# A change to a kernel

A Trainium2 kernel in raw Bass. Each change is traced through the code before it is run; then its result is given, and at the end why.

## The inputs

From the reference program:

~~~python
kernel_name = 'mk_hybrid_d1_jaxref_r8_4f3e2b'
~~~

The reference program's inputs, by name, type and shape:

~~~text
L0_attn_a_x: float32 [2, 1024, 128]
L0_attn_a_Wq1: float32 [128, 128]
L0_attn_a_Wq2: float32 [128, 128]
L0_attn_a_Wk1: float32 [128, 128]
L0_attn_a_Wk2: float32 [128, 128]
L0_attn_a_Wv: float32 [128, 256]
L0_attn_a_Wc: float32 [256, 128]
L0_attn_a_lq1: float32 [16, 8]
L0_attn_a_lk1: float32 [16, 8]
L0_attn_a_lq2: float32 [16, 8]
L0_attn_a_lk2: float32 [16, 8]
L0_attn_b_Wq: float32 [128, 1024]
L0_attn_b_Wk: float32 [128, 1024]
L0_attn_b_Wv: float32 [128, 1024]
L0_attn_b_Wo: float32 [1024, 128]
L0_attn_b_Wa: float32 [128, 16]
L0_attn_b_ba: float32 [16]
L0_ffn_router_w: float32 [8, 128]
L0_ffn_w_gate: float32 [8, 128, 512]
L0_ffn_w_up: float32 [8, 128, 512]
L0_ffn_w_down: float32 [8, 512, 128]
~~~

## The kernel

This version passes the check below. Parts that the changes do not touch are left out, as marked.

~~~python
import math
from contextlib import ExitStack
import concourse.bass as bass
from concourse import mybir
F32 = mybir.dt.float32
BF16 = mybir.dt.bfloat16
U32 = mybir.dt.uint32
ALU = mybir.AluOpType
ACT = mybir.ActivationFunctionType
AX = mybir.AxisListType
P = 128
LAMBDA_INIT = 0.8 - 0.6 * math.exp(-0.3 * (2 - 1))
LN_EPS = 1e-5
NEG = -1e30
class Chain:
    def __init__(self, eng, sem, base=0):
        self.eng, self.sem, self.n, self.base = eng, sem, 0, base
    def link(self, ins):
        self.n += 1
        ins.then_inc(self.sem, 1)
        self.eng.wait_ge(self.sem, self.base + self.n)
def from_(t, lo):
    return not isinstance(t, int) or t >= lo
# ... lines 24 to 30 left out
def layer_norm(nc, tag, X, XN, XNT, ident, NT, x_loaded=None):
    with ExitStack() as ctx:
# ... lines 33 to 43 left out
        tp_free = nc.alloc_semaphore(f"{tag}_tp_free")
# ... lines 45 to 79 left out
def diff_attention(nc, X, W3, ident, identb, io, scratch, load_next):
    NB, NTOK, D, H, HS = 2, 1024, 128, 16, 8
    NT = NB * NTOK // P
    KB = NTOK // P
    G = NB * H // 2
    U = 4
    VW = 32
# ... lines 87 to 92 left out
    with ExitStack() as ctx:
        def sb(name, shape, dt=F32):
            return ctx.enter_context(nc.sbuf_tensor(name, shape, dt))
        def sem(name):
# ... lines 97 to 100 left out
        with ExitStack() as c2:
            XNT = c2.enter_context(nc.sbuf_tensor("a_XNT", [P, NT * P], F32))
            W = c2.enter_context(nc.sbuf_tensor("a_W", [P, 4, P], F32))
            WV = c2.enter_context(nc.sbuf_tensor("a_WV", [P, 2 * P], F32))
# ... lines 105 to 204 left out
        with ExitStack() as c2:
            def s2(name):
                return nc.alloc_semaphore(name)
            NQ = 3
            half = NQ * U * NTOK // 2
            QS, KS = (W3[:, i * half:(i + 1) * half].bitcast(BF16).rearrange("p (s u n) -> p s u n", s=NQ, u=U)
# ... lines 211 to 225 left out
            s2_done, exp_done, mask_done, pv_done, pv_free, m_part = map(
# ... lines 227 to 240 left out
            with nc.Block() as block:
# ... lines 242 to 271 left out
                def _(pe):
# ... lines 273 to 302 left out
                    def step(g, s, next_loads):
# ... lines 304 to 339 left out
                def _(pool):
                    nc.gpsimd.memset(maskb[:], 0.0).then_inc(pool_init, 1)
                    pool.wait_ge(pool_init, 1)
                    nc.gpsimd.affine_select(out=maskb[:], in_=maskb[:], compare_op=ALU.is_ge, fill=NEG, base=0,
                                            pattern=[[-1, P]], channel_multiplier=1).then_inc(const_s, 1)
                    with pool.Fori(0, G) as g:
                        for i in sorted(diag_at):
                            pool.wait_ge(exp_done, g * N2 + (i + 1))
                            nc.gpsimd.tensor_tensor(gate[:, diag_at[i]:diag_at[i] + 1], ident[:, 0:1], ident[:, 0:1], ALU.add)
                            nc.gpsimd.affine_select(out=PB[:, i % NPB, 0:P], in_=PB[:, i % NPB, 0:P],
                                                    compare_op=ALU.is_ge, fill=0.0, base=0, pattern=[[1, P]],
                                                    channel_multiplier=-1).then_inc(mask_done, 1)
# ... lines 352 to 374 left out
        with ExitStack() as c2:
            def sb2(name, shape, dt=F32):
                return c2.enter_context(nc.sbuf_tensor(name, shape, dt))
# ... lines 378 to 381 left out
            rd = sb2("rd", [P, 16, 2, 2])
# ... lines 383 to 388 left out
            wc_loaded, tp_done, tp_free, c_step, var_ready, sd_ready, yn_ready, yt_done, ynt_ready, oc_done, x_added = map(
# ... lines 390 to 464 left out
class Router:
    E, TOPK, FF = 8, 2, 512
    NT = 16
    SLOTS = NT * TOPK + E - 1
def load_experts(nc, sp, W3, io, loaded):
    E, FF = Router.E, Router.FF
# ... lines 471 to 476 left out
def moe(nc, tag, X, W3, ident, io, scratch, experts_loaded):
    E, FF, NT, SLOTS = Router.E, Router.FF, Router.NT, Router.SLOTS
# ... lines 479 to 483 left out
    with ExitStack() as ctx:
        def sb(name, shape, dt=F32):
            return ctx.enter_context(nc.sbuf_tensor(f"{tag}_{name}", shape, dt))
        def sem(name):
# ... lines 488 to 491 left out
        with ExitStack() as c2:
            def sb2(name, shape, dt=F32):
                return c2.enter_context(nc.sbuf_tensor(f"{tag}_{name}", shape, dt))
# ... lines 495 to 514 left out
            tiles, ends, base = (sb2(k, [P, E]) for k in ("tiles", "ends", "base"))
# ... lines 516 to 522 left out
            with nc.Block() as block:
# ... lines 524 to 528 left out
                def _(pool):
# ... lines 530 to 538 left out
                    nc.gpsimd.affine_select(out=tri[:], in_=tri[:], compare_op=ALU.is_gt, fill=0.0, base=0,
                                            pattern=[[1, P]], channel_multiplier=-1).then_inc(const_r, 1)
# ... lines 541 to 618 left out
        with ExitStack() as c2:
            def sb2(name, shape, dt=F32):
                return c2.enter_context(nc.sbuf_tensor(f"{tag}_{name}", shape, dt))
# ... lines 622 to 639 left out
            with nc.Block() as block:
# ... lines 641 to 657 left out
                def _(pe):
# ... lines 659 to 693 left out
                    def step(s, b):
# ... lines 695 to 754 left out
        with ExitStack() as c2:
# ... lines 756 to 758 left out
            with nc.Block() as block:
# ... lines 760 to 767 left out
                def _(dve):
                    for q in range(4):
                        dve.wait_ge(gathered[q], 16 * 8)
                        for k in range(2):
                            if k:
                                dve.wait_ge(added, 4 * (2 * q + 1))
# ... lines 774 to 780 stand in the diff
    EPS, SHIFT = 1e-6, 2.0
    with ExitStack() as ctx:
        def sb(name, shape, dt=F32):
            return ctx.enter_context(nc.sbuf_tensor("d_" + name, shape, dt))
        def sem(name):
            return nc.alloc_semaphore("d_" + name)
        XNT = sb("XNT", [P, NT * P])
        WQ, WK, WV = (sb(n, [P, H * DH]) for n in ("WQ", "WK", "WV"))
        WO = sb("WO", [P, HP, D])
# ... lines 790 to 798 stand in the diff
        wb_loaded = sem("w_loaded")
        with ExitStack() as c2:
            XN = c2.enter_context(nc.sbuf_tensor("d_XN", [P, NT, P], F32))
            with nc.Block() as blk:
                @blk.sync
                def _(sp):
                    for w, n in ((WA, "Wa"), (WK, "Wk"), (WV, "Wv"), (WQ, "Wq")):
                        sp.dma_start(w[:], io[n]).then_inc(wb_loaded, 16)
                    sp.dma_start(ba[:], io["ba"].partition_broadcast(P)).then_inc(wb_loaded, 16)
                    sp.dma_start(WO[:], io["Wo"].rearrange("(k p) d -> p k d", p=P)).then_inc(wb_loaded, 16)
            layer_norm(nc, "d_ln", X, XN, XNT, ident, NT)
        with ExitStack() as c2:
            zz, mz, ez, lz = (c2.enter_context(nc.sbuf_tensor("d_" + n, [P, NT, H], F32)) for n in ("zz", "mz", "ez", "lz"))
# ... lines 812 to 821 stand in the diff
                    nc.gpsimd.memset(ones[:], 1.0).then_inc(const_d, 1)
                    nc.gpsimd.memset(triu[:], 1.0).then_inc(const_d, 1)
# ... lines 824 to 835 stand in the diff
                    for t in range(NT):
                        last = nc.tensor.matmul(ZP[:, t * H:(t + 1) * H], XNT[:, t * P:(t + 1) * P], WA[:],
                                                start=True, stop=True)
                    last.then_inc(z_done, 1)
                    pe.wait_ge(const_d, 7)
                    pe.wait_ge(la_ready, 1)
# ... lines 842 to 847 stand in the diff
                    nc.scalar.activation(ez[:], mz[:], ACT.Exp).then_inc(ez_ready, 1)
                    act.wait_ge(ez1_ready, 1)
                    nc.scalar.activation(lz[:], ez[:], ACT.Ln).then_inc(lz_ready, 1)
                    act.wait_ge(l_ready, 1)
                    nc.scalar.activation(eL[:], L[:], ACT.Exp).then_inc(e_ready, 1)
                    act.wait_ge(rem_ready, 1)
                    nc.scalar.activation(wk[:], rem[:], ACT.Exp).then_inc(e_ready, 1)
                    tp = TP[:, 0:NT * H].rearrange("p (t k h) -> p t k h", t=NT, h=2)
# ... lines 856 to 861 stand in the diff
                    dve.wait_ge(z_done, 1)
                    zp = ZP[:, 0:NT * H].rearrange("p (t h) -> p t h", h=H)
                    chain.link(nc.vector.tensor_tensor(zz[:], zp, ba[:].unsqueeze(1).to_broadcast([P, NT, H]), ALU.add))
                    chain.link(nc.vector.tensor_scalar_add(zz[:], zz[:], SHIFT))
                    nc.vector.scalar_tensor_tensor(out=mz[:], in0=zz[:], scalar=-1.0, in1=zz[:], op0=ALU.mult,
                                                   op1=ALU.min).then_inc(mz_ready, 1)
                    dve.wait_ge(ez_ready, 1)
                    nc.vector.tensor_scalar_add(ez[:], ez[:], 1.0).then_inc(ez1_ready, 1)
                    dve.wait_ge(lz_ready, 1)
                    nc.vector.scalar_tensor_tensor(out=la[:], in0=zz[:], scalar=0.0, in1=lz[:], op0=ALU.min,
                                                   op1=ALU.subtract).then_inc(la_ready, 1)
                    dve.wait_ge(l_done, 1)
                    nc.vector.tensor_copy(L[:].rearrange("p t h -> p (t h)"), LP[:, 0:NT * H]).then_inc(l_ready, 1)
# ... lines 875 to 898 stand in the diff
        def psum(name, shape):
            return ctx.enter_context(nc.psum_tensor("d_" + name, shape, F32))
# ... lines 901 to 985 stand in the diff
                        hp = 2 * i + j
# ... lines 987 to 992 stand in the diff
                        last = nc.tensor.matmul(OI[:, j * VW:(j + 1) * VW], WB[:, i % 2, j, :], V1[:, b, h, :],
                                                start=True, stop=True)
                    last.then_inc(intra_done, 1)
                def state(t, b, c):
                    if c == 0:
# ... lines 998 to 1052 stand in the diff
                    act.wait_ge(proj_done, n * 6 + (j + 1))
                    if from_(n, 1):
                        act.wait_ge(elu_done, n * 4 + (k - 3))
                    nc.scalar.activation(enegs[:, k], PA[:, j % 2], ACT.Relu, scale=-1.0).then_inc(neg_done, 1)
                    act.wait_ge(neg_done, n * 4 + (k + 1))
                    nc.scalar.activation(etmp[:, k], enegs[:, k], ACT.Exp, scale=-1.0).then_inc(exp_done, 1)
                def v_copy(n, b, c):
# ... lines 1060 to 1065 stand in the diff
                    act.wait_ge(kt_done, n * 2 + (c + 1))
                    if from_(n, 2):
                        act.wait_ge(at_done, (n - 1) * 4)
                    for h in range(2):
                        q = slice(64 * h, 64 * h + 64)
                        last = nc.scalar.activation(KTZ[q, b, 4 * c:4 * c + 4, h, :], TR[q], ACT.Copy)
                    last.then_inc(kt_copied, 1)
                def yt_copy(t, c):
                    act.wait_ge(yt_done, t * 2 + (c + 1))
# ... lines 1075 to 1114 stand in the diff
                step(NT - 1, (NT - 1) % 2, last=True)
                yt_copy(NT - 1, 0)
                yt_copy(NT - 1, 1)
            @block.gpsimd
            def _(pool):
# ... lines 1120 to 1180 stand in the diff
                    dve.wait_ge(exp_done, n * 4 + (k + 1))
                    nc.vector.scalar_tensor_tensor(out=dst, in0=PA[:, j % 2], scalar=0.0, in1=etmp[:, k], op0=ALU.max,
                                                   op1=ALU.add).then_inc(elu_done, 1)
                def elu_keys(n, b):
                    if from_(n, 2):
                        dve.wait_ge(kt_done, (n - 1) * 2)
                        dve.wait_ge(ks_done, n - 1)
                    for c in range(2):
                        elu(n, c, c, Kn[:, b, c * 512:(c + 1) * 512])
                def elu_queries(n, b):
                    if from_(n, 2):
# ... lines 1192 to 1227 stand in the diff
                        last = nc.vector.tensor_tensor(S[q, 4 * c:4 * c + 4, h, :],
                                                       SU[q, 0:4 * VW].rearrange("p (k v) -> p k v", v=VW),
                                                       SD[q, 4 * c:4 * c + 4, h, :], ALU.add)
                    last.then_inc(supd_done, 1)
                def add_out(t):
                    dve.wait_ge(wo_done, t + 1)
                    xs = X[:, bass.ds(t, 1), :].rearrange("p o d -> p (o d)")
                    nc.vector.tensor_tensor(xs, xs, SU[:, 0:D], ALU.add).then_inc(x_added, 1)
# ... lines 1236 to 1272 stand in the diff
    with ExitStack() as ctx:
        X = ctx.enter_context(nc.sbuf_tensor("X", [P, NT, P], F32))
        W3 = ctx.enter_context(nc.sbuf_tensor("W3", [P, 3 * Router.E * Router.FF], F32))
        experts_loaded = ctx.enter_context(nc.semaphore("experts_loaded"))
        zeros_stored = ctx.enter_context(nc.semaphore("zeros_stored"))
        ident = ctx.enter_context(nc.sbuf_tensor("ident", [P, P], F32))
        identb = ctx.enter_context(nc.sbuf_tensor("identb", [P, P], BF16))
        zeros_ready = ctx.enter_context(nc.semaphore("zeros_ready"))
        ident_zero = ctx.enter_context(nc.semaphore("ident_zero"))
        out_stored = ctx.enter_context(nc.semaphore("out_stored"))
        scratch = {"qk": nc.dram_tensor("qk_parts", [2, 3, 16, 2, 2, 8, 1024], BF16, kind="Internal"),
                   "xs": nc.dram_tensor("xs_rows", [Router.SLOTS * P, P], F32, kind="Internal"),
                   "ys": nc.dram_tensor("ys_rows", [Router.SLOTS * P, P], F32, kind="Internal")}
        with nc.Block() as block:
            @block.gpsimd
            def _(pool):
# ... lines 1289 to 1291 left out
                for m in (ident, identb):
                    nc.gpsimd.affine_select(out=m[:], in_=m[:], compare_op=ALU.not_equal, fill=1.0, base=0,
                                            pattern=[[-1, P]], channel_multiplier=1).then_inc(ident_zero, 1)
# ... lines 1295 to 1304 left out
        f = {n[len("L0_ffn_"):]: ap for n, ap in io.items() if n.startswith("L0_ffn_")}
        with nc.cleanup_on_exit():
            diff_attention(nc, X, W3, ident, identb, a, scratch,
                           lambda sp: load_experts(nc, sp, W3, f, experts_loaded))
        if upto != "attn_a":
            with nc.cleanup_on_exit():
                moe(nc, "m1", X, W3, ident, f, scratch, experts_loaded)
# ... lines 1312 to 1318 stand in the diff
        with nc.Block() as block:
            @block.sync
            def _(sp):
                sp.dma_start(out.rearrange("b (t p) d -> p (b t) d", p=P), X[:]).then_inc(out_stored, 16)
                sp.wait_ge(out_stored, 16)
_INS = ["L0_attn_a_x", "L0_attn_a_Wq1", "L0_attn_a_Wq2", "L0_attn_a_Wk1", "L0_attn_a_Wk2", "L0_attn_a_Wv", "L0_attn_a_Wc",
# ... lines 1325 to 1327 left out
def kernel(**inputs):
# ... lines 1329 to 1332 left out
    arrays, io = {}, {}
    for name in _INS:
        a = _np.ascontiguousarray(inputs[name])
        arrays[f"in_{name}"] = a
        io[name] = nc.dram_tensor(f"in_{name}", a.shape, mybir.dt.from_np(a.dtype), kind="ExternalInput").ap()
# ... lines 1338 to 1341 left out
~~~

## The check

Each version is built for the chip and then run in the instruction-level simulator with its race detector on. The run must end, and the outputs must be finite and agree with the reference within bounds. A version can fail by a data race, a semaphore race, a deadlock, NaN or inf, wrong values, a read of memory that it has not written, or a refusal by the build. The simulator fills memory that was never written with NaN and refuses most reads of bytes that still belong to an earlier tile. The race detector takes semaphore waits and drains, with what follows from them, as order. Queue order serves between TensorE's matmuls and transposes, except in the row-tile case below; on another engine it does not order a compute instruction's write after an earlier compute instruction's read, whatever the distance. It also counts as data races, when nothing orders them, two engines on one PSUM bank and 32-partition quadrant, reads included; two matmuls from different row tiles of one tiling mode into one bank and quadrant; and two Pool instructions in which different Q7 cores both read or both write the same 16 partitions, the cores being counted from each operand's start partition. A wait on an engine's compute instruction covers its earlier compute instructions. Most reads of SBUF or PSUM bytes last written under another tensor's name are refused, padding included.

## Change 1, to the kernel above

~~~diff
--- before.py
+++ after.py
@@ -774,7 +774,7 @@
                             for t in range(4 * q, 4 * q + 4):
                                 nc.vector.scalar_tensor_tensor(out=X[:, t, :], in0=GB[:, t, k, :], scalar=wts[:, k, t:t + 1],
                                                                in1=X[:, t, :], op0=ALU.mult, op1=ALU.add).then_inc(added, 1)
-def decay_attention(nc, X, ident, io):
+def decay_attention(nc, X, ident, identb, io):
     NT, CPS, D, H, DH = 16, 8, 128, 16, 64
     HP, HG = H // 2, 4
     VW = DH + 1
@@ -790,9 +790,11 @@
         WA = sb("WA", [P, H])
         ba = sb("ba", [P, H])
         triu = sb("triu", [P, P])
-        far = sb("far", [P, P])
+        later = sb("later", [P, P], BF16)
+        LT = sb("LT", [3 * H, NT, P], BF16)
+        pick = sb("pick", [3 * H, H, P], BF16)
         ones = sb("ones", [P, P])
-        la, L, eL, wk, rem = (sb(n, [P, NT, H]) for n in ("la", "L", "eL", "wk", "rem"))
+        la, L, nL, eL, wk, rem = (sb(n, [P, NT, H]) for n in ("la", "L", "nL", "eL", "wk", "rem"))
         dec = sb("dec", [P, NT, HP])
         S = sb("S", [P, HP, 2, VW])
         V1 = sb("V1", [P, 2, H, VW])
@@ -812,10 +814,13 @@
             ZP = c2.enter_context(nc.psum_tensor("d_ZP", [P, 512], F32))
             LP = c2.enter_context(nc.psum_tensor("d_LP", [P, 512], F32))
             TP = c2.enter_context(nc.psum_tensor("d_TP", [P, 512], F32))
-            const_d, z_done, step, mz_ready, ez_ready, ez1_ready, lz_ready, la_ready, l_done, rem_ready, l_ready, e_ready = map(
+            LTP = c2.enter_context(nc.psum_tensor("d_LTP", [3 * H, NT // 4, 512], F32))
+            Lp = c2.enter_context(nc.sbuf_tensor("d_Lp", [P, NT, 3, H], BF16))
+            Lr = c2.enter_context(nc.sbuf_tensor("d_Lr", [P, NT, H], F32))
+            const_d, z_done, step, mz_ready, ez_ready, ez1_ready, lz_ready, la_ready, l_done, rem_ready, l_ready, e_ready, lp_ready, lt_done = map(
                 lambda n: nc.alloc_semaphore("d_" + n),
                 ("const", "z_done", "step", "mz_ready", "ez_ready", "ez1_ready", "lz_ready", "la_ready", "l_done",
-                 "rem_ready", "l_ready", "e_ready"))
+                 "rem_ready", "l_ready", "e_ready", "lp_ready", "lt_done"))
             with nc.Block() as block:
                 @block.gpsimd
                 def _(pool):
@@ -824,12 +829,18 @@
                     pool.wait_ge(const_d, 2)
                     nc.gpsimd.affine_select(out=triu[:], in_=triu[:], compare_op=ALU.is_ge, fill=0.0, base=0,
                                             pattern=[[1, P]], channel_multiplier=-1).then_inc(const_d, 1)
-                    nc.gpsimd.memset(far[:], 0.0).then_inc(const_d, 1)
+                    nc.gpsimd.memset(later[:], 0.0).then_inc(const_d, 1)
                     pool.wait_ge(const_d, 4)
-                    nc.gpsimd.affine_select(out=far[:], in_=far[:], compare_op=ALU.is_ge, fill=-NEG, base=0,
+                    nc.gpsimd.affine_select(out=later[:], in_=later[:], compare_op=ALU.is_ge, fill=NEG, base=0,
                                             pattern=[[1, P]], channel_multiplier=-1).then_inc(const_d, 1)
                     nc.gpsimd.memset(S[:], 0.0).then_inc(const_d, 1)
                     nc.gpsimd.memset(V1[:], 1.0).then_inc(const_d, 1)
+                    nc.gpsimd.memset(pick[:], 0.0).then_inc(const_d, 1)
+                    for part in range(3):
+                        pool.wait_ge(const_d, 8 + part)
+                        nc.gpsimd.affine_select(out=pick[:], in_=pick[:], compare_op=ALU.not_equal, fill=1.0,
+                                                base=-H * part, pattern=[[-1, H], [0, P]],
+                                                channel_multiplier=1).then_inc(const_d, 1)
                 @block.tensor
                 def _(pe):
                     pe.wait_ge(wb_loaded, 16 * 6)
@@ -842,6 +853,11 @@
                     laf = la[:].rearrange("p t h -> p (t h)")
                     nc.tensor.matmul(LP[:, 0:NT * H], triu[:], laf, start=True, stop=True)
                     nc.tensor.matmul(TP[:, 0:NT * H], ones[:], laf, start=True, stop=True).then_inc(l_done, 1)
+                    pe.wait_ge(lp_ready, 1)
+                    for t in range(NT):
+                        nc.tensor.matmul(LTP[:, t // 4, (t % 4) * P:(t % 4 + 1) * P],
+                                         Lp[:, t].rearrange("p a h -> p (a h)"), identb[:],
+                                         start=True, stop=True).then_inc(lt_done, 1)
                 @block.scalar
                 def _(act):
                     act.wait_ge(mz_ready, 1)
@@ -856,6 +872,9 @@
                     for h in range(2):
                         q = slice(64 * h, 64 * h + 64)
                         nc.scalar.activation(dec[q], tp[q, :, :, h], ACT.Exp).then_inc(e_ready, 1)
+                    for q in range(NT // 4):
+                        act.wait_ge(lt_done, 4 * q + 4)
+                        nc.scalar.activation(LT[:, 4 * q:4 * q + 4].rearrange("p t n -> p (t n)"), LTP[:, q], ACT.Copy)
                 @block.vector
                 def _(dve):
                     chain = Chain(dve, step)
@@ -875,24 +894,28 @@
                     dve.wait_ge(l_ready, 1)
                     nc.vector.tensor_tensor(rem[:].rearrange("p t h -> p (t h)"), TP[:, 0:NT * H],
                                             L[:].rearrange("p t h -> p (t h)"), ALU.subtract).then_inc(rem_ready, 1)
+                    nc.vector.tensor_scalar_mul(nL[:], L[:], -1.0)
+                    chain.link(nc.vector.tensor_copy(Lp[:, :, 0], L[:]))
+                    chain.link(nc.vector.tensor_tensor(Lr[:], L[:], Lp[:, :, 0], ALU.subtract))
+                    chain.link(nc.vector.tensor_copy(Lp[:, :, 1], Lr[:]))
+                    nc.vector.tensor_tensor(Lp[:, :, 2], Lr[:], Lp[:, :, 1], ALU.subtract).then_inc(lp_ready, 1)
                     dve.wait_ge(e_ready, 4)
                     for t in range(0, NT, CPS):
                         nc.vector.memset(eL[:, t, :], 0.0)
                         nc.vector.memset(dec[:, t, :], 0.0)
         xc = sb("xc", [P, 2, P])
-        lac = sb("lac", [P, 2, H])
+        nlc = sb("nlc", [P, 2, H])
         etmp = sb("etmp", [P, 4, 512])
         enegs = sb("enegs", [P, 4, 512])
         Kn = sb("Kn", [P, 2, H * DH])
         QT = sb("QT", [P, 2, HP, P])
         KTZ = sb("KTZ", [P, 2, HP, 2, P])
-        KS = sb("KS", [P, H * DH])
+        KS = sb("KS", [P, 2, H * DH])
         SD = sb("SD", [P, HP, 2, VW])
         DM = sb("DM", [P, 2, 4, P])
-        LM = sb("LM", [P, 2, 4, P])
         WB = sb("WB", [P, 2, 4, P])
         ox = sb("ox", [P, 4, VW])
-        O = sb("O", [P, H, VW])
+        O = sb("O", [P, 2, H, VW])
         rd = sb("rd", [P, H])
         YN = sb("YN", [P, H * DH])
         YTS = sb("YTS", [P, HP, P])
@@ -901,85 +924,89 @@
         PA, AT, LB = psum("PA", [P, 2, 512]), psum("AT", [P, 4, P]), psum("LB", [P, 4, P])
         OI, OX = psum("OI", [P, 512]), psum("OX", [P, 512])
         TR, SU = psum("TR", [P, 4, P]), psum("SU", [P, 512])
-        (ktz_zero, xc_ready, proj_done, elu_done, v_done, exp_done, yt_done, yt_copied, kt_done, kt_copied, lb_done,
-         at_done, sub_done, expd_done, lm_ready, neg_done, w_done, inter_done, intra_done, ox_ready, comb_done, rd_step, rd_ready,
-         yn_done, wo_done, x_added, su_done, ks_done, sd_done, supd_done) = map(
-            sem, ("ktz_zero", "xc_ready", "proj_done", "elu_done", "v_done", "exp_done", "yt_done", "yt_copied",
-                  "kt_done", "kt_copied", "lb_done", "at_done", "sub_done", "expd_done", "lm_ready", "neg_done", "w_done", "inter_done",
-                  "intra_done", "ox_ready", "comb_done", "rd_step", "rd_ready", "yn_done", "wo_done", "x_added", "su_done",
-                  "ks_done", "sd_done", "supd_done"))
+        names = ("ktz_zero", "xc_ready", "proj_done", "elu_done", "v_done", "exp_done", "yt_done", "yt_copied", "kt_done",
+                 "kt_copied", "lb_done", "at_done", "expd_done", "neg_done", "w_done", "inter_done", "intra_done",
+                 "ox_ready", "comb_done", "rd_step", "rd_ready", "yn_done", "wo_done", "x_added", "su_done", "ks_done",
+                 "sd_done", "supd_done")
+        (ktz_zero, xc_ready, proj_done, elu_done, v_done, exp_done, yt_done, yt_copied, kt_done,
+         kt_copied, lb_done, at_done, expd_done, neg_done, w_done, inter_done, intra_done,
+         ox_ready, comb_done, rd_step, rd_ready, yn_done, wo_done, x_added, su_done, ks_done,
+         sd_done, supd_done) = map(sem, names)
         with nc.Block() as block:
             @block.tensor
             def _(pe):
-                def project_natural(n, b, j, W, c):
-                    nc.tensor.matmul(PA[:, j % 2, :], xc[:, b], W[:, c * 512:(c + 1) * 512], start=True, stop=True)\
+                def project_natural(b, bank, W, c):
+                    nc.tensor.matmul(PA[:, bank, :], xc[:, b], W[:, c * 512:(c + 1) * 512], start=True, stop=True)\
                       .then_inc(proj_done, 1)
                 def keys(n, b):
                     pe.wait_ge(xc_ready, n + 1)
                     for c in range(2):
                         if from_(n, 1):
                             pe.wait_ge(elu_done, n * 4 + (c - 1))
-                        project_natural(n, b, c, WK, c)
-                def values(n, b):
-                    for c in range(2):
-                        pe.wait_ge(elu_done, n * 4 + (c + 1))
-                        project_natural(n, b, 2 + c, WV, c)
-                def queries(n, b):
-                    for c in range(2):
-                        pe.wait_ge(v_done, n * 2 + (c + 1))
-                        for j in range(4):
-                            hp = 4 * c + j
-                            last = nc.tensor.matmul(PA[:, c, j * P:(j + 1) * P], WQ[:, hp * P:(hp + 1) * P], xc[:, b],
-                                                    start=True, stop=True)
-                        last.then_inc(proj_done, 1)
-                def keys_turn(n, b, first):
-                    pe.wait_ge(elu_done, n * 4 + 2)
-                    for c in range(2):
-                        if c:
-                            pe.wait_ge(kt_copied, n * 2 + 1)
-                        elif not first:
-                            if isinstance(n, int) and n == 1:
-                                pe.wait_ge(kt_copied, 2)
-                            else:
-                                pe.wait_ge(yt_copied, (n - 1) * 2)
-                        for j in range(4):
-                            hp = 4 * c + j
-                            last = nc.tensor.transpose(TR[:, j], Kn[:, b, hp * P:(hp + 1) * P], ident[:])
-                        last.then_inc(kt_done, 1)
-                def outputs_turn(t):
-                    pe.wait_ge(yn_done, t + 1)
-                    for c in range(2):
-                        if c:
-                            pe.wait_ge(yt_copied, t * 2 + 1)
-                        else:
-                            pe.wait_ge(kt_copied, t_keys(t))
-                        for j in range(4):
-                            hp = 4 * c + j
-                            last = nc.tensor.transpose(TR[:, j], YN[:, hp * P:(hp + 1) * P], ident[:])
-                        last.then_inc(yt_done, 1)
-                def t_keys(t):
-                    return t * 2 + 4 if not isinstance(t, int) or t < NT - 1 else 2 * NT
+                        project_natural(b, c, WK, c)
+                def values(n, b, c):
+                    pe.wait_ge(elu_done, n * 4 + (c + 1))
+                    project_natural(b, c, WV, c)
+                def queries(n, b, c):
+                    pe.wait_ge(v_done, n * 2 + (c + 1))
+                    for j in range(4):
+                        hp = 4 * c + j
+                        last = nc.tensor.matmul(PA[:, c, j * P:(j + 1) * P], WQ[:, hp * P:(hp + 1) * P], xc[:, b],
+                                                start=True, stop=True)
+                    last.then_inc(proj_done, 1)
+                def keys_turn(n, b, c):
+                    if c:
+                        pe.wait_ge(kt_copied, n * 2 + 1)
+                    else:
+                        pe.wait_ge(elu_done, n * 4 + 2)
+                        if from_(n, 2):
+                            pe.wait_ge(yt_copied, (n - 1) * 2)
+                        elif n == 1:
+                            pe.wait_ge(kt_copied, 2)
+                    for j in range(4):
+                        hp = 4 * c + j
+                        last = nc.tensor.transpose(TR[:, j], Kn[:, b, hp * P:(hp + 1) * P], ident[:])
+                    last.then_inc(kt_done, 1)
+                def outputs_turn(t, c):
+                    if c:
+                        pe.wait_ge(yt_copied, t * 2 + 1)
+                    else:
+                        pe.wait_ge(yn_done, t + 1)
+                        pe.wait_ge(kt_copied, t * 2 + 4 if not isinstance(t, int) or t < NT - 1 else 2 * NT)
+                    for j in range(4):
+                        hp = 4 * c + j
+                        last = nc.tensor.transpose(TR[:, j], YN[:, hp * P:(hp + 1) * P], ident[:])
+                    last.then_inc(yt_done, 1)
                 def project_out(t, half_updates):
                     pe.wait_ge(yt_copied, t * 2 + 2)
                     pe.wait_ge(supd_done, half_updates)
                     for hp in range(HP):
                         last = nc.tensor.matmul(SU[:, 0:D], YTS[:, hp], WO[:, hp], start=(hp == 0), stop=(hp == HP - 1))
                     last.then_inc(wo_done, 1)
-                def decays_and_scores(t, b, i):
-                    pe.wait_ge(sub_done, t * 4 + i)
+                def decays(t, b, i):
+                    if i or from_(t, 1):
+                        pe.wait_ge(expd_done, t * 4 + i)
+                    nc.tensor.matmul(LB[:], identb[:], later[:].unsqueeze(1).to_broadcast([P, 4, P]),
+                                     start=True, stop=False, skip_group_check=True)
                     for j in range(4):
-                        h = 4 * i + j
-                        last = nc.tensor.matmul(LB[:, j], lac[:, b, h:h + 1].to_broadcast([P, P]), triu[:],
-                                                start=True, stop=True)
+                        last = nc.tensor.matmul(LB[:, j], pick[:, 4 * i + j],
+                                                LT[:, bass.ds(t, 1), :].rearrange("p o n -> p (o n)"),
+                                                start=False, stop=(j == 3), skip_group_check=True)
                     last.then_inc(lb_done, 1)
-                    pe.wait_ge(w_done, t * 4 + i)
+                def scores(t, b, i):
+                    if i or from_(t, 1):
+                        pe.wait_ge(w_done, t * 4 + i)
+                    if i % 2 == 0:
+                        pe.wait_ge(kt_copied, t * 2 + (1 + i // 2))
+                        pe.wait_ge(elu_done, t * 4 + (3 + i // 2))
                     for j in range(4):
                         h = 4 * i + j
                         last = nc.tensor.matmul(AT[:, j], KTZ[:, b, h // 2, h % 2, :], QT[:, b, h // 2, :],
                                                 start=True, stop=True)
                     last.then_inc(at_done, 1)
-                def products(t, b, i):
-                    pe.wait_ge(comb_done, t * 4 + i)
+                def across_chunks(t, b, i):
+                    if i or from_(t, 1):
+                        pe.wait_ge(comb_done, t * 4 + i)
                     if from_(t, 1) and i % 2 == 0:
                         pe.wait_ge(supd_done, t * 2 + (i // 2 - 1))
                     for j in range(2):
@@ -987,6 +1014,7 @@
                         last = nc.tensor.matmul(OX[:, 2 * j * VW:2 * (j + 1) * VW], QT[:, b, hp, :],
                                                 S[:, hp].rearrange("p h v -> p (h v)"), start=True, stop=True)
                     last.then_inc(inter_done, 1)
+                def within_chunk(t, b, i):
                     pe.wait_ge(w_done, t * 4 + (i + 1))
                     for j in range(4):
                         h = 4 * i + j
@@ -998,55 +1026,67 @@
                         pe.wait_ge(ks_done, t + 1)
                         if from_(t, 1):
                             pe.wait_ge(supd_done, t * 2)
+                    elif from_(t, 1):
+                        pe.wait_ge(x_added, t)
                     else:
-                        if from_(t, 1):
-                            pe.wait_ge(x_added, t)
+                        pe.wait_ge(supd_done, 1)
                     for j in range(4):
                         for h in range(2):
                             hh = 2 * (4 * c + j) + h
                             last = nc.tensor.matmul(SU[64 * h:64 * h + 64, j * VW:(j + 1) * VW],
-                                                    KS[:, hh * DH:(hh + 1) * DH], V1[:, b, hh, :], start=True, stop=True)
+                                                    KS[:, b, hh * DH:(hh + 1) * DH], V1[:, b, hh, :],
+                                                    start=True, stop=True)
                     last.then_inc(su_done, 1)
+                def slot(t, b, i, last=False):
+                    if i < 3:
+                        decays(t, b, i + 1)
+                    elif not last:
+                        decays(t + 1, 1 - b, 0)
+                    across_chunks(t, b, i)
+                    within_chunk(t, b, i)
+                    if i < 3:
+                        scores(t, b, i + 1)
+                    elif not last:
+                        scores(t + 1, 1 - b, 0)
                 def step(t, b, last=False):
                     first = isinstance(t, int) and t == 0
                     n, nb = t + 1, 1 - b
-                    decays_and_scores(t, b, 0)
+                    slot(t, b, 0)
+                    if not first:
+                        state(t - 1, nb, 1)
                     if not last:
                         keys(n, nb)
-                    products(t, b, 0)
-                    decays_and_scores(t, b, 1)
-                    if not last:
-                        values(n, nb)
-                    products(t, b, 1)
-                    decays_and_scores(t, b, 2)
-                    if not last:
-                        queries(n, nb)
-                    if not first:
-                        outputs_turn(t - 1)
+                    slot(t, b, 1)
                     state(t, b, 0)
-                    products(t, b, 2)
-                    decays_and_scores(t, b, 3)
-                    if not last:
-                        keys_turn(n, nb, False)
+                    for c in range(2):
+                        if not last:
+                            values(n, nb, c)
+                        if not first:
+                            outputs_turn(t - 1, c)
+                    slot(t, b, 2)
+                    for c in range(2):
+                        if not last:
+                            keys_turn(n, nb, c)
+                            queries(n, nb, c)
+                    slot(t, b, 3, last)
                     if not first:
                         project_out(t - 1, t * 2 + 1)
-                    else:
-                        pe.wait_ge(supd_done, 1)
-                    state(t, b, 1)
-                    products(t, b, 3)
                 pe.wait_ge(ktz_zero, 1)
                 keys(0, 0)
-                values(0, 0)
-                queries(0, 0)
-                keys_turn(0, 0, True)
-                pe.wait_ge(kt_copied, 2)
-                pe.wait_ge(elu_done, 4)
+                for c in range(2):
+                    values(0, 0, c)
+                for c in range(2):
+                    keys_turn(0, 0, c)
+                    queries(0, 0, c)
+                decays(0, 0, 0)
+                scores(0, 0, 0)
                 step(0, 0)
                 step(1, 1)
                 over_pairs(pe, 2, NT - 1, step)
                 step(NT - 1, (NT - 1) % 2, last=True)
-                outputs_turn(NT - 1)
-                project_out(NT - 1, 2 * NT)
+                for c in range(2):
+                    outputs_turn(NT - 1, c)
+                project_out(NT - 1, 2 * NT - 1)
             @block.scalar
             def _(act):
                 def exp_(n, k, j):
@@ -1060,6 +1100,7 @@
                     act.wait_ge(proj_done, n * 6 + (3 + c))
                     if from_(n, 2):
                         act.wait_ge(intra_done, (n - 1) * 4)
+                        act.wait_ge(su_done, (n - 1) * 2)
                     nc.scalar.activation(V1[:, b, 8 * c:8 * c + 8, 0:DH], PA[:, c].rearrange("p (h v) -> p h v", v=DH),
                                          ACT.Copy).then_inc(v_done, 1)
                 def kt_copy(n, b, c):
@@ -1075,40 +1116,44 @@
                     if from_(t, 1):
                         act.wait_ge(wo_done, t)
                     nc.scalar.activation(YTS[:, 4 * c:4 * c + 4], TR[:], ACT.Copy).then_inc(yt_copied, 1)
-                def exp_decay(t, i):
-                    act.wait_ge(sub_done, t * 4 + (i + 1))
-                    nc.scalar.activation(DM[:, i % 2], DM[:, i % 2], ACT.Exp).then_inc(expd_done, 1)
+                def exp_decay(t, b, i):
+                    act.wait_ge(lb_done, t * 4 + (i + 1))
+                    if i == 0:
+                        act.wait_ge(xc_ready, t + 1)
+                    if i >= 2 or from_(t, 1):
+                        act.wait_ge(w_done, t * 4 + (i - 1))
+                    for j in range(4):
+                        h = 4 * i + j
+                        last = nc.scalar.activation(DM[:, i % 2, j], LB[:, j], ACT.Exp, bias=nlc[:, b, h:h + 1])
+                    last.then_inc(expd_done, 1)
                 def step(t, b, last=False):
                     first = isinstance(t, int) and t == 0
                     n, nb = t + 1, 1 - b
-                    exp_decay(t, 0)
+                    exp_decay(t, b, 1)
                     if not last:
                         exp_(n, 0, 0)
                         exp_(n, 1, 1)
-                    exp_decay(t, 1)
+                    exp_decay(t, b, 2)
+                    for c in range(2):
+                        if not last:
+                            v_copy(n, nb, c)
+                        if not first:
+                            yt_copy(t - 1, c)
+                    exp_decay(t, b, 3)
                     if not last:
-                        v_copy(n, nb, 0)
-                        v_copy(n, nb, 1)
-                    exp_decay(t, 2)
-                    if not last:
-                        exp_(n, 2, 4)
-                        exp_(n, 3, 5)
-                    if not first:
-                        yt_copy(t - 1, 0)
-                        yt_copy(t - 1, 1)
-                    exp_decay(t, 3)
-                    if not last:
-                        kt_copy(n, nb, 0)
-                        kt_copy(n, nb, 1)
+                        for c in range(2):
+                            kt_copy(n, nb, c)
+                            exp_(n, 2 + c, 4 + c)
+                        exp_decay(n, nb, 0)
                 act.wait_ge(ktz_zero, 1)
                 exp_(0, 0, 0)
                 exp_(0, 1, 1)
                 v_copy(0, 0, 0)
                 v_copy(0, 0, 1)
-                exp_(0, 2, 4)
-                exp_(0, 3, 5)
-                kt_copy(0, 0, 0)
-                kt_copy(0, 0, 1)
+                for c in range(2):
+                    kt_copy(0, 0, c)
+                    exp_(0, 2 + c, 4 + c)
+                exp_decay(0, 0, 0)
                 step(0, 0)
                 step(1, 1)
                 over_pairs(act, 2, NT - 1, step)
@@ -1120,61 +1165,53 @@
                 def x_copy(n, b):
                     if from_(n, 2):
                         pool.wait_ge(proj_done, (n - 1) * 6)
-                        pool.wait_ge(lb_done, (n - 1) * 4)
+                        pool.wait_ge(expd_done, (n - 1) * 4)
                     nc.gpsimd.tensor_copy(xc[:, b], XNT[:, bass.ds(n * P, P)])
-                    nc.gpsimd.tensor_copy(lac[:, b], la[:, bass.ds(n, 1), :].rearrange("p o h -> p (o h)"))\
+                    nc.gpsimd.tensor_copy(nlc[:, b], nL[:, bass.ds(n, 1), :].rearrange("p o h -> p (o h)"))\
                       .then_inc(xc_ready, 1)
-                def masked_sums(t, i):
-                    pool.wait_ge(sub_done, t * 4 + (i - 1))
-                    nc.gpsimd.tensor_tensor(LM[:, i % 2], L[:, bass.ds(t, 1), 4 * i:4 * i + 4]
-                                            .rearrange("p o h -> p (o h)").unsqueeze(2).to_broadcast([P, 4, P]),
-                                            far[:].unsqueeze(1).to_broadcast([P, 4, P]), ALU.add).then_inc(lm_ready, 1)
                 def keys_decayed(t, b):
                     pool.wait_ge(elu_done, t * 4 + 2)
-                    if from_(t, 1):
-                        pool.wait_ge(su_done, t * 2)
-                    nc.gpsimd.tensor_tensor(KS[:].rearrange("p (h v) -> p h v", v=DH),
+                    if from_(t, 2):
+                        pool.wait_ge(su_done, (t - 1) * 2)
+                    nc.gpsimd.tensor_tensor(KS[:, b].rearrange("p (h v) -> p h v", v=DH),
                                             Kn[:, b].rearrange("p (h v) -> p h v", v=DH),
                                             wk[:, bass.ds(t, 1), :].rearrange("p o h -> p (o h)").unsqueeze(2)
                                             .to_broadcast([P, H, DH]), ALU.mult).then_inc(ks_done, 1)
-                def state_decayed(t):
+                def state_decayed(t, c):
                     if from_(t, 1):
-                        pool.wait_ge(supd_done, t * 2)
-                    nc.gpsimd.tensor_tensor(SD[:].rearrange("p k h v -> p k (h v)"), S[:].rearrange("p k h v -> p k (h v)"),
-                                            dec[:, bass.ds(t, 1), :].rearrange("p o h -> p (o h)").unsqueeze(2)
-                                            .to_broadcast([P, HP, 2 * VW]), ALU.mult).then_inc(sd_done, 1)
-                def divide(t):
+                        pool.wait_ge(supd_done, t * 2 + (c - 1))
+                    q = slice(4 * c, 4 * c + 4)
+                    nc.gpsimd.tensor_tensor(SD[:, q].rearrange("p k h v -> p k (h v)"),
+                                            S[:, q].rearrange("p k h v -> p k (h v)"),
+                                            dec[:, bass.ds(t, 1), q].rearrange("p o h -> p (o h)").unsqueeze(2)
+                                            .to_broadcast([P, 4, 2 * VW]), ALU.mult).then_inc(sd_done, 1)
+                def divide(t, b):
                     pool.wait_ge(rd_ready, t + 1)
                     if from_(t, 1):
                         pool.wait_ge(yt_done, t * 2)
-                    nc.gpsimd.tensor_tensor(YN[:].rearrange("p (h v) -> p h v", v=DH), O[:, :, 0:DH],
+                    nc.gpsimd.tensor_tensor(YN[:].rearrange("p (h v) -> p h v", v=DH), O[:, b, :, 0:DH],
                                             rd[:].unsqueeze(2).to_broadcast([P, H, DH]), ALU.mult).then_inc(yn_done, 1)
                 def step(t, b, last=False, copy=True):
                     first = isinstance(t, int) and t == 0
-                    n = t + 1
                     if not first:
-                        divide(t - 1)
-                    masked_sums(t, 2)
-                    keys_decayed(t, b)
-                    state_decayed(t)
-                    masked_sums(t, 3)
+                        divide(t - 1, 1 - b)
+                    state_decayed(t, 1)
+                    if not last:
+                        keys_decayed(t + 1, 1 - b)
+                        state_decayed(t + 1, 0)
                     if copy:
                         x_copy(t + 2, b)
-                    if not last:
-                        masked_sums(n, 0)
-                        masked_sums(n, 1)
                 nc.gpsimd.memset(KTZ[:], 0.0).then_inc(ktz_zero, 1)
                 x_copy(0, 0)
                 x_copy(1, 1)
-                for i in range(2):
-                    nc.gpsimd.tensor_tensor(LM[:, i], L[:, 0, 4 * i:4 * i + 4].unsqueeze(2).to_broadcast([P, 4, P]),
-                                            far[:].unsqueeze(1).to_broadcast([P, 4, P]), ALU.add).then_inc(lm_ready, 1)
+                state_decayed(0, 0)
+                keys_decayed(0, 0)
                 step(0, 0)
                 step(1, 1)
                 over_pairs(pool, 2, NT - 2, step)
                 step(NT - 2, (NT - 2) % 2, copy=False)
                 step(NT - 1, (NT - 1) % 2, last=True, copy=False)
-                divide(NT - 1)
+                divide(NT - 1, (NT - 1) % 2)
             @block.vector
             def _(dve):
                 def elu(n, k, j, dst):
@@ -1192,36 +1229,32 @@
                         dve.wait_ge(inter_done, (n - 1) * 4)
                     for c in range(2):
                         elu(n, 2 + c, 4 + c, QT[:, b, 4 * c:4 * c + 4].rearrange("p k q -> p (k q)"))
-                def subtract(t, i):
-                    dve.wait_ge(lb_done, t * 4 + (i + 1))
-                    dve.wait_ge(lm_ready, t * 4 + (i + 1))
-                    nc.vector.tensor_tensor(DM[:, i % 2], LB[:], LM[:, i % 2], ALU.subtract).then_inc(sub_done, 1)
                 def weigh(t, i):
                     dve.wait_ge(expd_done, t * 4 + (i + 1))
                     dve.wait_ge(at_done, t * 4 + (i + 1))
                     if i >= 2 or from_(t, 1):
                         dve.wait_ge(intra_done, t * 4 + (i - 1))
                     nc.vector.tensor_tensor(WB[:, i % 2], AT[:], DM[:, i % 2], ALU.mult).then_inc(w_done, 1)
-                def combine(t, i):
+                def combine(t, b, i):
                     dve.wait_ge(intra_done, t * 4 + (i + 1))
-                    if i == 0 and from_(t, 1):
-                        dve.wait_ge(yn_done, t)
+                    if i == 0 and from_(t, 2):
+                        dve.wait_ge(yn_done, t - 1)
                     nc.vector.tensor_tensor(ox[:], OX[:, 0:4 * VW].rearrange("p (h v) -> p h v", v=VW),
                                             eL[:, bass.ds(t, 1), 4 * i:4 * i + 4].rearrange("p o h -> p (o h)")
                                             .unsqueeze(2).to_broadcast([P, 4, VW]), ALU.mult).then_inc(ox_ready, 1)
                     dve.wait_ge(ox_ready, t * 4 + (i + 1))
-                    nc.vector.tensor_tensor(O[:, 4 * i:4 * i + 4].rearrange("p h v -> p (h v)"), OI[:, 0:4 * VW],
+                    nc.vector.tensor_tensor(O[:, b, 4 * i:4 * i + 4].rearrange("p h v -> p (h v)"), OI[:, 0:4 * VW],
                                             ox[:].rearrange("p h v -> p (h v)"), ALU.add).then_inc(comb_done, 1)
-                def reciprocals(t):
+                def reciprocals(t, b):
                     dve.wait_ge(comb_done, t * 4 + 4)
                     if from_(t, 1):
                         dve.wait_ge(yn_done, t)
-                    nc.vector.tensor_scalar_add(rd[:], O[:, :, DH], EPS).then_inc(rd_step, 1)
+                    nc.vector.tensor_scalar_add(rd[:], O[:, b, :, DH], EPS).then_inc(rd_step, 1)
                     dve.wait_ge(rd_step, t + 1)
                     nc.vector.reciprocal(rd[:], rd[:]).then_inc(rd_ready, 1)
                 def update(t, c):
                     dve.wait_ge(su_done, t * 2 + (c + 1))
-                    dve.wait_ge(sd_done, t + 1)
+                    dve.wait_ge(sd_done, t * 2 + (c + 1))
                     dve.wait_ge(inter_done, t * 4 + (2 * c + 2))
                     for h in range(2):
                         q = slice(64 * h, 64 * h + 64)
@@ -1236,37 +1269,32 @@
                 def step(t, b, last=False):
                     first = isinstance(t, int) and t == 0
                     n, nb = t + 1, 1 - b
-                    subtract(t, 0)
+                    combine(t, b, 0)
+                    weigh(t, 1)
                     if not first:
-                        combine(t - 1, 3)
-                        reciprocals(t - 1)
                         update(t - 1, 1)
                     if not last:
                         elu_keys(n, nb)
-                    weigh(t, 0)
-                    subtract(t, 1)
-                    combine(t, 0)
-                    weigh(t, 1)
-                    subtract(t, 2)
-                    combine(t, 1)
+                    combine(t, b, 1)
+                    weigh(t, 2)
+                    update(t, 0)
+                    combine(t, b, 2)
+                    weigh(t, 3)
                     if not last:
                         elu_queries(n, nb)
-                    weigh(t, 2)
-                    subtract(t, 3)
-                    combine(t, 2)
-                    update(t, 0)
+                    combine(t, b, 3)
+                    reciprocals(t, b)
+                    if not last:
+                        weigh(n, 0)
                     if not first:
                         add_out(t - 1)
-                    weigh(t, 3)
                 elu_keys(0, 0)
                 elu_queries(0, 0)
+                weigh(0, 0)
                 step(0, 0)
                 step(1, 1)
                 over_pairs(dve, 2, NT - 1, step)
                 step(NT - 1, (NT - 1) % 2, last=True)
-                combine(NT - 1, 3)
-                reciprocals(NT - 1)
-                update(NT - 1, 1)
                 add_out(NT - 1)
 def program(nc, io, out, upto="all"):
     NT = 16
@@ -1312,7 +1340,7 @@
         if upto not in ("attn_a", "ffn1"):
             d = {n[len("L0_attn_b_"):]: ap for n, ap in io.items() if n.startswith("L0_attn_b_")}
             with nc.cleanup_on_exit():
-                decay_attention(nc, X, ident, d)
+                decay_attention(nc, X, ident, identb, d)
         if upto == "all":
             with nc.cleanup_on_exit():
                 moe(nc, "m2", X, W3, ident, f, scratch, experts_loaded)
~~~

### Trace

1. Hunks, in order.
- Signature of `decay_attention` gains `identb`; the call in `program` passes it.
- `far` becomes `later` (bf16). `LT`, `pick` (48 partitions, bf16) and `nL` are new.
- `LTP` takes 4 PSUM banks; `Lp`, `Lr`, `lp_ready` and `lt_done` are new.
- Pool setup: `later` with fill NEG, `pick` with three selects, `const_d` now reaching 11.
- PE setup: 16 matmuls into `LTP`. ACT setup: 4 copies into `LT`. DVE setup: `nL` and the three-part split.
- Buffers: `lac` becomes `nlc`, `KS` and `O` get two halves, `LM` goes; `sub_done` and `lm_ready` go.
- PE main block: `decays` by accumulation in LB, `scores`, `across_chunks`, `within_chunk`, a new `step`, and a new tail.
- ACT: the exponential reads LB with a bias, in a new order; `v_copy` gains a `su_done` wait.
- Pool: `masked_sums` goes; `state_decayed` works by halves.
- DVE: `subtract` goes, new order, tail calls dropped.

2. Setup values. Does `pick` select the right rows? The select tests p - h - 16*part; equality gives 1, so column block h has ones at rows h, 16+h and 32+h. `Lp[:, t]` flattened is part-major, so `LT` row 16a+h is part a of head h. The pick matmul therefore sums the three parts of L[n,h] on every output partition. `later` keeps 0 where n >= p and gives -1e30 elsewhere; `identb` carries it unchanged. Exp of (L[n] - L[p] - masked) follows from the bias `nL`. The values agree with the old `LB - LM`.

3. Setup order. `const_d`: ones 1, triu 2 and 3, later 4 and 5, S 6, V1 7, pick 8, then selects at 9, 10, 11, each behind `wait_ge(const_d, 8 + part)`. The DVE chain links each dependent step of the split, and `lp_ready` covers the last. ACT waits `lt_done` at 4, 8, 12, 16, each a whole bank, so no bank is read while PE writes it. PSUM: 3 + 4 = 7 banks here; 2+1+1+1+1+1+1 = 8 later. SBUF in the main block comes to about 199,900 bytes per partition against roughly 212,992, so space holds.

4. LB accumulation. The Trainium skill's PSUM page says `first_mm` clears the whole bank's bits over the written quadrants. Only the `identb` matmul starts; it writes all 512 columns, and the four pick matmuls add onto set bits. One group is open in that bank, so the sum is right. K goes from 128 to 48, both starting at row 0; these are not different row tiles of one mode.

5. LB, DM, AT and WB reuse. `decays(t, b, i)` waits `expd_done` t*4+i, the previous reader of LB. `exp_decay` waits `w_done` t*4+i-1, the `weigh` two back on the same DM half. `scores` waits `w_done` t*4+i for AT. `weigh(n, 0)` waits `intra_done` n*4-1, which is `within_chunk(t, 2)`, the last user of WB half 0. All close for t = 0, 2 and 15.

6. PA and TR. `proj_done` runs keys 1, 2, values 3, 4, queries 5, 6; ACT waits for exactly those. For n = 2, `keys_turn` waits `yt_copied` 2, the copies of `outputs_turn(0)`. `outputs_turn(0)` waits `kt_copied` 4. In the tail `outputs_turn(15, 0)` follows `project_out(14, ...)`, which waited `yt_copied` 30, so TR is free.

7. Pool buffers. `state_decayed(t, c)` waits `supd_done` 2t+c-1, the update of that half; `update` waits `sd_done` 2t+c+1, matching the issue order (0,0), (0,1), (1,0). `KS[:, b]` is rewritten after `su_done` (t-1)*2, both halves of chunk t-2. `nlc` waits `expd_done` (n-1)*4. `V1` waits intra and state of n-2. `O[:, b]` at t >= 2 waits `yn_done` t-1, that is `divide(t-2)`. These hold.

8. Is there a cycle? At t = 0 PE needs `w_done` 1 from the DVE prologue, which needs `expd_done` 1 and `at_done` 1, both issued before PE's `step(0, 0)`. At t = 2 Pool's `divide(1)` needs `rd_ready` 2 from DVE step 1; `state(1, nb, 1)` needs `x_added` 1 from the end of DVE step 1; `keys(3, ...)` needs `xc_ready` 4 from Pool step 1. No wait points forward.

9. The SU bank, in PE order: state(0,0); state(0,1) behind `supd_done` 1; state(1,0) behind 2; project_out(0) behind 3; state(1,1) behind `x_added` 1. So in the loop, the write after each `project_out` is guarded by `pe.wait_ge(x_added, t)` in `state` with c = 1, the reader being `add_out`'s `nc.vector.tensor_tensor(xs, xs, SU[:, 0:D], ALU.add)`.

10. The tail of SU. Step 15 issues `project_out(14, 31)`. Then come `outputs_turn(15, c)` and `project_out(NT - 1, 2 * NT - 1)`, with no `state(15, ..., 1)` between: that call now belongs to the step after, which does not exist. What holds `project_out(15)` back from SU? It waits `yt_copied` 32 and `supd_done` 31; the second was already met for `project_out(14)`. Neither is `x_added` 15.

11. Could `add_out(14)` be covered through another path? `yt_copied` 32 comes from `yt_copy(15, 1)`, which waits `yt_done` 32 and `wo_done` 15. `outputs_turn(15, 0)` waits `yn_done` 16; Pool's `divide(15)` waits `rd_ready` 16; that comes from `reciprocals(15)`. On DVE the last step ends `combine(t, b, 3)`, `reciprocals(t, b)`, then `add_out(t - 1)`. `add_out(14)` stands after `reciprocals(15)`, so the wait does not cover it. `update(15, 0)`, the source of `supd_done` 31, is earlier still. `wo_done` 15 is what `add_out(14)` itself waits for, so it orders the wrong direction. PE never waits `x_added` 15.

12. So DVE's read of `SU[:, 0:D]` in `add_out(14)` and PE's write of `SU[:, 0:D]` in `project_out(15)` have no order between them. In time the read will probably come first, since the other path goes through Pool, PE and ACT, but timing is not order, and the check takes only waits and drains. Same bank and quadrants also make it a PSUM bank pair. In the old tail, `state(15, b, 1)` waited `x_added` and the output projection waited `supd_done` 32; both guards left together.

13. Weighing: the values, legality, space and steady loop close. The one open pair is the final SU rewrite, present on every schedule as an unordered pair. The forecast is a data race reported on the `SU` tensor near the end of the decay attention.

Verdict before the run: it fails with a data race (chance of passing: 7 in 100).

### Result

The version failed with a data race.

~~~text
PsumBankConflict: PSUM bank conflict (core 0): PE WRITE(d_SU) and the earlier DVE READ(d_SU) both use PSUM bank 7, partitions 0-31, and nothing orders them: the earlier instruction is DVE instruction #1673 and engine PE is only synchronized with DVE instructions through #1672.
Prior Instruction I-8038 : DVE TensorTensor wait:S[d_wo_done]>=15 out=[dt.float32@X_set+1792:[[2048, 128], [1, 128]]] in=[dt.float32@X_set+1792:[[2048, 128], [1, 128]], dt.float32@d_SU_set:[[512, 128], [1, 128]]] op=AluOpType.add  update:S[d_x_added]++1
Current Instruction I-6875 :  PE Matmult wait:S[d_supd_done]>=31 out=[dt.float32@d_SU_set:[[512, 128], [1, 128]]] in=[dt.float32@d_WO_set:[[1024, 128], [1, 128]], dt.float32@d_YTS_set:[[1024, 128], [1, 128]]] start_tensor_calc=True stop_tensor_calc=False tile_size=(128, 128) tile_position=(0, 0) 
~~~

## Trying a fix

Step 12 found this pair. DVE instruction #1673, waiting `d_wo_done` 15, is `add_out(14)`; the PE matmul waiting `d_supd_done` 31 opens `project_out(15)`. PE is synchronized through #1672 only. The tail, which lost `state(15, b, 1)`, must wait `x_added` 15 itself.

~~~diff
--- before.py
+++ after.py
@@ -1087,4 +1087,5 @@
                 for c in range(2):
                     outputs_turn(NT - 1, c)
+                pe.wait_ge(x_added, NT - 1)
                 project_out(NT - 1, 2 * NT - 1)
             @block.scalar
~~~

`x_added` reaches 15 when `add_out(14)` completes, so the first write of `project_out(15)` then follows that read. No cycle arises: `add_out(14)` needs `wo_done` 15 from `project_out(14)`, issued earlier on PE. The sixteenth increment comes from `add_out(15)`, which waits `wo_done` 16 and so follows the new wait. No buffer is added. The remaining risk is a hidden fault in the output values or in what runs afterwards. Chance of passing: 91 in 100.

The patched version passed the check.

The pass confirms that the wait for `x_added` 15 orders the last rewrite of `SU` after its reader, and that the check finds no second fault behind it; the patched version was not run on a chip. The patch cures the fault. It only orders the last `project_out` after `add_out(14)`, and keeps the rest of the change. By the code, a wait for `x_added` `t` inside `project_out` would also do; that form was not run.

## Why change 1 failed

The deciding rule is that two engines on one PSUM bank and quadrant must be ordered; it comes from the message and agrees with the Trainium skill's PSUM page. Before the change, the last chunk's own second `state` call carried that order. The page says that an actual overlap raises `PSUM_COLLISION` and spoils data. Nothing orders the failing pair on a chip, but PE's long path through Pool and ACT makes overlap unlikely; this is an estimate, as the version was not run on a chip.

The trace in hindsight. The forecast was right, and by the real cause. Steps 10 and 11 decided it, and both hold: the first found the unguarded projection, the second followed the remaining wait to the DVE instruction just before the reader.

The patched version's pass settles the closed doubts about values, space, deadlock and reuse in the simulator.

To carry over. When a software pipeline moves a stage into the next iteration, check the final iteration: a moved call that no longer runs there may have carried the only wait that orders the reuse of a buffer, here a PSUM bank. Trace what each remaining wait covers down to the exact instruction, since one that reaches the neighbour just before the reader does not cover the reader.
